# A change to a kernel

A Trainium2 kernel in Tile for eight cores. Each change is traced through the code before it is run; then its result is given, and at the end why.

## The inputs

From the reference program:

~~~python
kernel_name = 'mk_adaln_d1_jaxref_r8_7e6d00'
_drawn_inputs = setup_float32
def setup_float32(seed: int=0):
    np.random.seed(seed)
    _w = jnp.asarray
    def _L0_attn_setup():
        import jax, jax.numpy as jnp
        import numpy as np
        B, S, D = (8, 256, 128)
        EPS = 1e-07
        def _loc_weights(steps):
            idx = jnp.arange(steps)
            location = jnp.abs(idx[None, :] - idx[:, None]).astype(jnp.float32)
            lw = 1.0 / (location + EPS) * (location != 0).astype(jnp.float32)
            return lw
        key = jax.random.key(0)
        kx, kw = jax.random.split(key)
        x = jax.random.normal(kx, (B, S, D), dtype=jnp.float32)
        limit = float(np.sqrt(6.0 / (D + D)))
        W = jax.random.uniform(kw, (D, D), dtype=jnp.float32, minval=-limit, maxval=limit)
        b = jnp.zeros((D,), dtype=jnp.float32)
        return {'x': x, 'W': W, 'b': b}
    _L0_attn_in = _L0_attn_setup()
    def _L0_ffn_setup():
        import jax, jax.numpy as jnp
        import numpy as np
        D_MODEL, D_FF, N_EXPERTS, TOP_K = (128, 512, 8, 2)
        BATCH, SEQ = (2, 256)
        key = jax.random.key(0)
        ks = jax.random.split(key, 10)
        s = 0.02
        return {'x': jax.random.normal(ks[0], (BATCH, SEQ, D_MODEL), jnp.float32), 'Wg': jax.random.normal(ks[1], (D_MODEL, N_EXPERTS), jnp.float32) * s, 'W1': jax.random.normal(ks[2], (N_EXPERTS, D_MODEL, D_FF), jnp.float32) * s, 'b1': jnp.zeros((N_EXPERTS, D_FF), jnp.float32), 'W2': jax.random.normal(ks[3], (N_EXPERTS, D_FF, D_MODEL), jnp.float32) * s, 'b2': jnp.zeros((N_EXPERTS, D_MODEL), jnp.float32), 'Ws1': jax.random.normal(ks[4], (D_MODEL, D_FF), jnp.float32) * s, 'bs1': jnp.zeros((D_FF,), jnp.float32), 'Ws2': jax.random.normal(ks[5], (D_FF, D_MODEL), jnp.float32) * s, 'bs2': jnp.zeros((D_MODEL,), jnp.float32)}
    _L0_ffn_in = _L0_ffn_setup()
    _L0_c = _w((lambda *s: np.random.randn(*s).astype(np.float32) * 0.05)(8, 128))
    _L0_wmod = _w((lambda *s: np.random.randn(*s).astype(np.float32) * 0.05)(128, 6 * 128) * 128 ** (-0.5))
    _d = {'L0_attn_x': _L0_attn_in['x'], 'L0_attn_W': _L0_attn_in['W'], 'L0_attn_b': _L0_attn_in['b'], 'L0_ffn_Wg': _L0_ffn_in['Wg'], 'L0_ffn_W1': _L0_ffn_in['W1'], 'L0_ffn_b1': _L0_ffn_in['b1'], 'L0_ffn_W2': _L0_ffn_in['W2'], 'L0_ffn_b2': _L0_ffn_in['b2'], 'L0_ffn_Ws1': _L0_ffn_in['Ws1'], 'L0_ffn_bs1': _L0_ffn_in['bs1'], 'L0_ffn_Ws2': _L0_ffn_in['Ws2'], 'L0_ffn_bs2': _L0_ffn_in['bs2'], 'L0_c': _L0_c, 'L0_wmod': _L0_wmod}
    _x0 = _d['L0_attn_x']
    _d['L0_attn_x'] = jax.random.normal(jax.random.fold_in(jax.random.key(0), 1), (8, 1024, 128), dtype=_x0.dtype)
    del _x0
    return _d
def setup_float32(seed=0):
    import zlib
    import numpy as np
    out = dict(_drawn_inputs(seed))
    spreads = {'L0_attn_b': (0.0, 0.8),
     'L0_ffn_b1': (0.0, 0.8),
     'L0_ffn_b2': (0.0, 0.462),
     'L0_ffn_bs1': (0.0, 0.8),
     'L0_ffn_bs2': (0.0, 0.336)}
    factors = {'L0_attn_W': 8.0,
     'L0_ffn_Wg': 2.872,
     'L0_ffn_W1': 5.207,
     'L0_ffn_W2': 4.073,
     'L0_ffn_Ws1': 3.706,
     'L0_ffn_Ws2': 2.849}
    for name, (base, spread) in spreads.items():
        noise = np.random.default_rng([zlib.crc32(name.encode()), seed]).standard_normal(out[name].shape)
        drawn = base * np.exp(spread * noise) if base else spread * noise
        out[name] = jnp.asarray(drawn.astype(out[name].dtype))
    for name, factor in factors.items():
        out[name] = (out[name] * factor).astype(out[name].dtype)
    return out
def setup_inputs():
    return {k: jnp.asarray(v).astype(jnp.bfloat16) for k, v in setup_float32(0).items()}
~~~

## The kernel

This version passes the check below.

~~~python
from contextlib import ExitStack
from itertools import chain
import ml_dtypes
import numpy as np
import concourse.bass as bass
from concourse import mybir
from concourse.libnrt import (
    PhysicalAddress,
    get_dma_mask_from_physical,
    logical_to_physical_core_id,
)
F32 = mybir.dt.float32
BF = mybir.dt.bfloat16
I32 = mybir.dt.int32
ALU = mybir.AluOpType
AF = mybir.ActivationFunctionType
ET = mybir.EngineType
EIGHT = ("core_a", "core_b", "hbm")
def input_shard_spec():
    return {"L0_attn_x": (EIGHT, None, None), "L0_c": (EIGHT, None)}
def kernel(tc, ins, outs):
    nc = tc.nc
    out = outs[0]
    x, W, b = ins["L0_attn_x"], ins["L0_attn_W"], ins["L0_attn_b"]
    Wg, W1, b1 = ins["L0_ffn_Wg"], ins["L0_ffn_W1"], ins["L0_ffn_b1"]
    W2, b2 = ins["L0_ffn_W2"], ins["L0_ffn_b2"]
    Ws1, bs1 = ins["L0_ffn_Ws1"], ins["L0_ffn_bs1"]
    Ws2, bs2 = ins["L0_ffn_Ws2"], ins["L0_ffn_bs2"]
    c, wmod = ins["L0_c"], ins["L0_wmod"]
    P = 128
    J = 8
    E = 8
    NQ = 4
    V, G, A, T = nc.vector, nc.gpsimd, nc.scalar, nc.tensor
    with ExitStack() as st:
        cp = st.enter_context(tc.tile_pool(name="const", bufs=1))
        wk = st.enter_context(tc.tile_pool(name="work", bufs=2))
        dp = st.enter_context(tc.tile_pool(name="dram", bufs=2, space=bass.MemoryType.DRAM))
        ps = st.enter_context(tc.tile_pool(name="psum", bufs=2, space=bass.MemoryType.PSUM))
        A.preload_act_table(AF.Tanh)
        K = 2 * J - 1
        dist = np.abs(8 * (np.arange(P)[:, None, None] - np.arange(P)[None, None, :])
                      - (np.arange(K)[None, :, None] - 7)).astype(np.float32)
        table = np.zeros((P, K + 2, P), np.float32)
        table[:, 2:] = (np.float32(1) / (dist + np.float32(1e-7))) * (dist != 0)
        table[:, 0] = np.eye(P)
        table[:, 1] = -np.eye(P)
        cdram = nc.inline_tensor(table.astype(ml_dtypes.bfloat16), name="loc_table")
        cst = cp.tile([P, K + 2, P], BF, name="cst")
        ident, negI = cst[:, 0, :], cst[:, 1, :]
        xt = cp.tile([P, J, P], BF, name="xt")
        xv = x[0].rearrange("(p j) d -> p j d", j=J)
        ccol = cp.tile([P, 1], BF, name="ccol")
        wm = cp.tile([P, 768], BF, name="wm")
        Wsb = cp.tile([P, P], BF, name="Wsb")
        bcol = cp.tile([P, 1], BF, name="bcol")
        nc.sync.dma_start(out=xt[:, 0:4, :], in_=xv[:, 0:4, :])
        nc.scalar.dma_start(out=ccol[:], in_=c.rearrange("o d -> d o"), allow_slow_non_contiguous=True)
        nc.scalar.dma_start(out=wm[:], in_=wmod[:, :])
        nc.sync.dma_start(out=xt[:, 4:8, :], in_=xv[:, 4:8, :])
        nc.sync.dma_start(out=cst[:, 0:11, :], in_=cdram[:, 0:11, :])
        nc.scalar.dma_start(out=Wsb[:], in_=W[:, :])
        nc.scalar.dma_start(out=bcol[:], in_=b.rearrange("(d o) -> d o", o=1), allow_slow_non_contiguous=True)
        nc.sync.dma_start(out=cst[:, 11:, :], in_=cdram[:, 11:, :])
        W1r = cp.tile([P, E + 1, 512], BF, name="W1r")
        W2r = cp.tile([P, E + 1, 4, P], BF, name="W2r")
        Wgr = cp.tile([P, E], BF, name="Wgr")
        b1r = cp.tile([1, E + 1, 512], BF, name="b1r")
        b2r = cp.tile([E + 1, P], BF, name="b2r")
        nc.sync.dma_start(out=Wgr[:], in_=Wg[:, :])
        nc.sync.dma_start(out=W1r[:, 0, :], in_=Ws1[:, :])
        nc.sync.dma_start(out=b1r[:, 0:1, :], in_=bs1.rearrange("(a b f) -> a b f", a=1, b=1))
        nc.sync.dma_start(out=b1r[:, 1:, :], in_=b1.rearrange("(a e) f -> a e f", a=1))
        nc.sync.dma_start(out=W1r[:, 1:5, :], in_=W1[0:4].rearrange("e d f -> d e f"))
        nc.sync.dma_start(out=W1r[:, 5:9, :], in_=W1[4:8].rearrange("e d f -> d e f"))
        nc.sync.dma_start(out=W2r[:, 0, :, :], in_=Ws2.rearrange("(k f) d -> f k d", f=P))
        nc.sync.dma_start(out=b2r[0:E, :], in_=b2[:, :])
        nc.sync.dma_start(out=b2r[E:E + 1, :], in_=bs2.rearrange("(a f) -> a f", a=1))
        for e in range(0, E, 4):
            nc.sync.dma_start(out=W2r[:, 1 + e:5 + e, :, :].rearrange("f e k d -> f (e k) d"),
                              in_=W2[e:e + 4].rearrange("e (k f) d -> f (e k) d", f=P))
        ones = cp.tile([P, P], F32, name="ones")
        zer = cp.tile([P, P], F32, name="zer")
        V.memset(ones[:], 1.0)
        V.memset(zer[:], 0.0)
        mhalf = cp.tile([P, 4], F32, name="mhalf")
        V.memset(mhalf[:], -0.5)
        identf = cp.tile([P, P], F32, name="identf")
        G.affine_select(out=identf[:], in_=ones[:], pattern=[[-1, P]], compare_op=ALU.is_equal,
                        fill=0.0, base=0, channel_multiplier=1)
        sel = cp.tile([E, E, P], BF, name="sel")
        G.tensor_copy(out=sel[:], in_=identf[0:E, 0:E].unsqueeze(2).to_broadcast([E, E, P]))
        M1 = cp.tile([P, P], F32, name="M1")
        G.affine_select(out=M1[:, 0:127], in_=zer[:, 0:127], pattern=[[0, 127]], compare_op=ALU.not_equal,
                        fill=-1.0, base=-127, channel_multiplier=1)
        G.memset(M1[:, 127:128], 0.0)
        G.tensor_tensor(out=M1[:, 0:127], in0=M1[:, 0:127], in1=identf[:, 0:127], op=ALU.add)
        e127 = cp.tile([1, P], BF, name="e127")
        V.memset(e127[:], 0.0)
        V.memset(e127[:, 127:128], 1.0)
        iota8 = cp.tile([P, E], F32, name="iota8")
        G.iota(out=iota8[:], pattern=[[1, E]], base=0, channel_multiplier=0,
               allow_small_or_imprecise_dtypes=True)
        n2s, cms = [], []
        for i in range(2):
            n2 = cp.tile([P, 2, P], F32, name=f"n2_{i}")
            G.memset(n2[:, :, P - 1:P], 1.0)
            n2s.append(n2)
            cm = cp.tile([P, 2, E + 2], BF, name=f"cm_{i}")
            G.memset(cm[:], 1.0)
            cms.append(cm)
        th = cp.tile([P, 1], F32, name="th")
        A.activation(out=th[:], in_=ccol[:], func=AF.Tanh, scale=0.5)
        sg = cp.tile([P, 1], F32, name="sg")
        V.tensor_scalar(out=sg[:], in0=th[:], scalar1=0.5, scalar2=0.5, op0=ALU.mult, op1=ALU.add)
        sl = cp.tile([P, 1], F32, name="sl")
        V.tensor_tensor(out=sl[:], in0=sg[:], in1=ccol[:], op=ALU.mult)
        hiB = cp.tile([P, P], BF, name="hiB")
        loB = cp.tile([P, P], BF, name="loB")
        V.tensor_scalar(out=hiB[:], in0=ones[:], scalar1=sl[:, 0:1], scalar2=None, op0=ALU.mult)
        lo = cp.tile([P, 1], F32, name="lo")
        V.tensor_tensor(out=lo[:], in0=sl[:], in1=hiB[:, 0:1], op=ALU.subtract)
        V.tensor_scalar(out=loB[:], in0=ones[:], scalar1=lo[:, 0:1], scalar2=None, op0=ALU.mult)
        mcp = ps.tile([P, 8], F32, name="mcp", tag="sp")
        cols = [0, 1, 3, 4]
        for n, j in enumerate(cols):
            T.matmul(mcp[:, n:n + 1], lhsT=wm[:, j * P:(j + 1) * P], rhs=hiB[:, 0:1], start=(n == 0), stop=False,
                     skip_group_check=True)
        for n, j in enumerate(cols):
            T.matmul(mcp[:, n:n + 1], lhsT=wm[:, j * P:(j + 1) * P], rhs=loB[:, 0:1], start=False, stop=(n == 3),
                     skip_group_check=True)
        mc = cp.tile([P, 4], F32, name="mc")
        V.tensor_copy(out=mc[:], in_=mcp[:, 0:4])
        V.tensor_scalar(out=mc[:, 1:4:2], in0=mc[:, 1:4:2], scalar1=1.0, scalar2=None, op0=ALU.add)
        sa_c, ca_c, sb_c, cb_c = (mc[:, i:i + 1] for i in range(4))
        def ln_stats(src, n, tag):
            stt = wk.tile([P, n, 6], F32, name="stt", tag=f"stt{tag}")
            mv = wk.tile([P, n, 2], F32, name="mv", tag=f"mv{tag}")
            for i, s in enumerate(src):
                V.bn_stats(out=stt[:, i, :], in_=s)
            for i in range(n):
                V.bn_aggr(out=mv[:, i, :], in_=stt[:, i, :])
            rs = wk.tile([P, n], F32, name="rs", tag=f"rs{tag}")
            V.tensor_scalar(out=rs[:], in0=mv[:, :, 1], scalar1=1e-5, scalar2=None, op0=ALU.add)
            G.tensor_tensor(out=rs[:], in0=rs[:], in1=mhalf[:, 0:n], op=ALU.pow)
            return mv, rs
        n1 = cp.tile([P, J, P], BF, name="n1")
        vt = cp.tile([P, J, P + 1], BF, name="vt")
        V.memset(vt[:, :, P:P + 1], 1.0)
        hT = cp.tile([P, J * P], BF, name="hT")
        xT = cp.tile([P, J * P], BF, name="xT")
        xs = cp.tile([P, J, P], F32, name="xs")
        bc32 = cp.tile([P, 1], F32, name="bc32")
        V.tensor_copy(out=bc32[:], in_=bcol[:])
        for h in range(2):
            js = range(4 * h, 4 * h + 4)
            mv, rs = ln_stats([xt[:, j, :] for j in js], 4, "a")
            for i, j in enumerate(js):
                V.tensor_scalar(out=n1[:, j, :], in0=xt[:, j, :], scalar1=mv[:, i, 0:1], scalar2=rs[:, i:i + 1],
                                op0=ALU.subtract, op1=ALU.mult)
            tp = ps.tile([P, 4, P], BF, name="tp", tag="sp")
            for i, j in enumerate(js):
                T.transpose(tp[:, i, :], n1[:, j, :], ident)
            A.activation(out=hT[:, 512 * h:512 * h + 512], in_=tp[:].rearrange("p a b -> p (a b)"),
                         func=AF.Identity, scale=ca_c, bias=sa_c)
            xp = ps.tile([P, 512], F32, name="xp", tag="sp")
            T.matmul(xp[:], lhsT=Wsb[:], rhs=hT[:, 512 * h:512 * h + 512], start=True, stop=True)
            A.activation(out=xT[:, 512 * h:512 * h + 512], in_=xp[:], func=AF.Identity, bias=bc32[:, 0:1])
        mbp = ps.tile([P, 512], F32, name="mbp", tag="hid")
        for n, w in enumerate((hiB, loB)):
            T.matmul(mbp[:, 0:384], lhsT=w[:], rhs=wm[:, 0:384], start=(n == 0), stop=False, skip_group_check=True)
            T.matmul(mbp[:, 384:512], lhsT=w[:], rhs=wm[:, 640:768], start=False, stop=(n == 1),
                     skip_group_check=True)
        mB = cp.tile([P, 512], F32, name="mB")
        A.copy(out=mB[:], in_=mbp[:])
        g2 = mB[:, 256:512]
        sgn = cp.tile([P, 256], F32, name="sgn")
        mag = cp.tile([P, 256], F32, name="mag")
        V.tensor_scalar(out=sgn[:], in0=g2, scalar1=0.0, scalar2=2.0, op0=ALU.is_ge, op1=ALU.mult)
        A.activation(out=mag[:], in_=mbp[:, 256:512], func=AF.Abs)
        G.tensor_scalar(out=mag[:], in0=mag[:], scalar1=0.25, scalar2=None, op0=ALU.max)
        V.scalar_tensor_tensor(out=g2, in0=sgn[:], scalar=-1.0, in1=mag[:], op0=ALU.add, op1=ALU.mult)
        gaB, gbB = mB[:, 256:384], mB[:, 384:512]
        gvB = cp.tile([P, P], BF, name="gvB")
        V.scalar_tensor_tensor(out=gvB[:], in0=mB[:, 128:256], scalar=1.0, in1=gaB, op0=ALU.add, op1=ALU.mult)
        for h in range(2):
            sl4 = slice(4 * h, 4 * h + 4)
            V.tensor_tensor(out=vt[:, sl4, 0:P], in0=n1[:, sl4, :],
                            in1=gvB[:].unsqueeze(1).to_broadcast([P, 4, P]), op=ALU.mult)
        saB = cp.tile([P, P], F32, name="saB")
        G.tensor_tensor(out=saB[:], in0=mB[:, 0:128], in1=gaB, op=ALU.mult)
        G.tensor_tensor(out=xs[:], in0=xt[:], in1=saB[:].unsqueeze(1).to_broadcast([P, J, P]), op=ALU.add)
        gb16 = cp.tile([P, P], BF, name="gb16")
        G.tensor_copy(out=gb16[:], in_=gbB)
        every = cp.tile([P, NQ, 8, 2 * P], BF, name="every")
        mine = cp.tile([P, J, P], BF, name="mine")
        x2 = cp.tile([P, J, P], F32, name="x2")
        W1p = cp.tile([P, E + 1, 512], BF, name="W1p")
        W2p = cp.tile([P, E + 1, 4, P], BF, name="W2p")
        b2p = cp.tile([E + 1, P], BF, name="b2p")
        Wgf = cp.tile([P, E], F32, name="Wgf")
        def ffn_weights():
            AT32 = cp.tile([P, P], F32, name="AT32")
            AT = cp.tile([P, P], BF, name="AT")
            G.tensor_scalar(out=AT32[:], in0=M1[:], scalar1=cb_c, scalar2=None, op0=ALU.mult)
            G.tensor_copy(out=AT32[:, 127:128], in_=sb_c)
            G.tensor_copy(out=AT[:], in_=AT32[:])
            Wg32 = cp.tile([P, E], F32, name="Wg32")
            V.tensor_copy(out=Wg32[:], in_=Wgr[:])
            gwp = ps.tile([P, E], F32, name="gwp", tag="sp")
            T.matmul(gwp[:], lhsT=AT32[:], rhs=Wg32[:], start=True, stop=True)
            V.tensor_copy(out=Wgf[:], in_=gwp[:])
            for e in range(0, E + 1, 2):
                n = min(2, E + 1 - e)
                wp = ps.tile([P, 2, 512], F32, name="wp", tag="hid")
                for i in range(n):
                    T.matmul(wp[:, i, :], lhsT=AT[:], rhs=W1r[:, e + i, :], start=True, stop=False)
                for i in range(n):
                    T.matmul(wp[:, i, :], lhsT=e127[:], rhs=b1r[:, e + i, :], start=False, stop=True)
                A.copy(out=W1p[:, e:e + n, :], in_=wp[:, 0:n, :])
            G.tensor_tensor(out=b2p[:], in0=b2r[:], in1=gb16[0:E + 1, :], op=ALU.mult)
            for e in range(E + 1):
                G.tensor_tensor(out=W2p[:, e], in0=W2r[:, e], in1=gb16[:].unsqueeze(1).to_broadcast([P, 4, P]),
                                op=ALU.mult)
        def attention(q):
            PT = wk.tile([P, J, 2 * P], BF, name="PT", tag="PT")
            for half in range(2):
                z = wk.tile([P, 4, 2 * P], F32, name="z", tag="z")
                for jp in range(2):
                    j1 = 4 * half + 2 * jp + 1
                    sp = ps.tile([P, 2, 2 * P], F32, name="sp", tag="sp")
                    for i in range(2):
                        jt = j1 - i
                        T.matmul(sp[:, i, :], lhsT=hT[:, jt * P:(jt + 1) * P], rhs=xT[:, 256 * q:256 * q + 256],
                                 start=True, stop=True, skip_group_check=True)
                    k0 = 2 * q - j1 + 7
                    base = cst[:, k0 + 2:k0 + 3, :]
                    lw = bass.AP(base.tensor, base.offset, [base.ap[0], (P, 2), (1, 2 * P)])
                    V.tensor_tensor(out=z[:, 2 * jp:2 * jp + 2, :], in0=sp[:], in1=lw, op=ALU.mult)
                    yield
                A.activation(out=z[:], in_=z[:], func=AF.Tanh)
                A.activation(out=PT[:, 4 * half:4 * half + 4, :], in_=z[:], func=AF.Exp)
                yield
            av = ps.tile([P, 2, P + 1], F32, name="av", tag="av", bufs=1)
            for i in range(2):
                T.matmul(av[:, i, :], lhsT=negI, rhs=vt[:, 2 * q + i, :], start=(i == 0), stop=False,
                         skip_group_check=True)
            for s in range(J):
                jt = s ^ 1
                for i in range(2):
                    T.matmul(av[:, i, :], lhsT=PT[:, s, i * P:(i + 1) * P], rhs=vt[:, jt, :], start=False,
                             stop=(s == J - 1 and i == 1), skip_group_check=True)
            rec = wk.tile([P, 2], F32, name="rec", tag="rec")
            V.tensor_scalar(out=rec[:], in0=av[:, :, P], scalar1=1e-7, scalar2=None, op0=ALU.add)
            V.reciprocal(out=rec[:], in_=rec[:])
            for i in range(2):
                js = 2 * q + i
                V.scalar_tensor_tensor(out=x2[:, js, :], in0=av[:, i, 0:P], scalar=rec[:, i:i + 1],
                                       in1=xs[:, js, :], op0=ALU.mult, op1=ALU.add)
            yield
        hAs, cTs, cBs = {}, {}, {}
        def gate(q):
            js = (2 * q, 2 * q + 1)
            mv, rs = ln_stats([x2[:, j, :] for j in js], 2, "b")
            n2, cm = n2s[q % 2], cms[q % 2]
            for i, j in enumerate(js):
                V.tensor_scalar(out=n2[:, i, 0:P - 1], in0=x2[:, j, 0:P - 1], scalar1=mv[:, i, 0:1],
                                scalar2=rs[:, i:i + 1], op0=ALU.subtract, op1=ALU.mult)
            yield
            tp = ps.tile([P, 2, P], F32, name="tpf", tag="av", bufs=1)
            for i in range(2):
                T.transpose(tp[:, i, :], n2[:, i, :], identf[:])
            nT = wk.tile([P, 2, P], F32, name="nT", tag="nT")
            A.copy(out=nT[:], in_=tp[:])
            hA = wk.tile([P, 2 * P], BF, name="hA", tag="hA", bufs=3)
            V.tensor_copy(out=hA[:], in_=tp[:].rearrange("p a b -> p (a b)"))
            hAs[q] = hA
            yield
            gp = ps.tile([P, 2, E], F32, name="gp", tag="av", bufs=1)
            for i in range(2):
                T.matmul(gp[:, i, :], lhsT=nT[:, i, :], rhs=Wgf[:], start=True, stop=True, skip_group_check=True)
            lg = wk.tile([P, 2, E], F32, name="lg", tag="lg")
            V.tensor_copy(out=lg[:], in_=gp[:])
            mx = wk.tile([P, 2, 8], F32, name="mx", tag="mx")
            ix = wk.tile([P, 2, 8], mybir.dt.uint32, name="ix", tag="ix")
            for i in range(2):
                V.max(out=mx[:, i, :], in_=lg[:, i, :])
            dv = wk.tile([P, 2], F32, name="dv", tag="dv")
            V.tensor_tensor(out=dv[:], in0=mx[:, :, 0], in1=mx[:, :, 1], op=ALU.subtract)
            A.activation(out=dv[:], in_=dv[:], func=AF.Tanh, scale=0.5)
            for i in range(2):
                V.max_index(out=ix[:, i, :], in_max=mx[:, i, :], in_values=lg[:, i, :])
            c1 = wk.tile([P, 2, E], F32, name="c1", tag="c1")
            c2 = wk.tile([P, 2, E], F32, name="c2", tag="c2")
            for k, dst in enumerate((c1, c2)):
                V.tensor_tensor(out=dst[:], in0=iota8[:].unsqueeze(1).to_broadcast([P, 2, E]),
                                in1=ix[:, :, k:k + 1].to_broadcast([P, 2, E]), op=ALU.is_equal)
            w = wk.tile([P, 2, 2], F32, name="w", tag="w")
            for k, sign in enumerate((0.5, -0.5)):
                V.tensor_scalar(out=w[:, :, k], in0=dv[:], scalar1=sign, scalar2=0.5, op0=ALU.mult, op1=ALU.add)
            for k, dst in enumerate((c1, c2)):
                V.tensor_tensor(out=dst[:], in0=dst[:], in1=w[:, :, k:k + 1].to_broadcast([P, 2, E]), op=ALU.mult)
            V.tensor_tensor(out=cm[:, :, 0:E], in0=c1[:], in1=c2[:], op=ALU.add)
            yield
            ctp = ps.tile([E + 1, 2, P], BF, name="ctp", tag="av", bufs=1)
            for i in range(2):
                T.transpose(ctp[:, i, :], cm[:, i, 0:E + 1], ident)
            cT = wk.tile([E + 1, 2, P], BF, name="cT", tag="cT", bufs=3)
            V.tensor_copy(out=cT[:], in_=ctp[:])
            cTs[q] = cT
            cBs[q] = None
            if q > 0:
                cd = dp.tile([E, 2 * P], BF, name="cd", tag="cd")
                cB = wk.tile([P, E, 2 * P], BF, name="cB", tag="cB")
                nc.sync.dma_start(out=cd[:], in_=cT[0:E].rearrange("e a b -> e (a b)"))
                nc.sync.dma_start(out=cB[:].rearrange("p e t -> p (e t)"),
                                  in_=cd[:].rearrange("(o e) t -> o (e t)", o=1).to_broadcast([P, E * 2 * P]))
                cBs[q] = cB
            yield
        ORDER = (0, 3, 1, 2, 6, 4, 5, 7, 8)
        def ffn(q):
            hA, cT, cB = hAs[q], cTs[q], cBs[q]
            y = ps.tile([P, 2, P], F32, name="y", tag="y", bufs=1)
            hcs = {0: hA[:]}
            for n, e in enumerate(ORDER):
                dve = e in (3, 6)
                if cB is not None and dve:
                    hc = hA[:]
                else:
                    if e not in hcs:
                        m = 1 if dve else 2
                        hc2 = wk.tile([P, 2, 2 * P], BF, name="hc2", tag="hc2")
                        if cB is not None:
                            src = cB[:, e - 1:e - 1 + m, :]
                        else:
                            cb = ps.tile([P, 2, 2 * P], F32, name="cb", tag="sp")
                            for i in range(m):
                                T.matmul(cb[:, i, :], lhsT=sel[:, e - 1 + i, :],
                                         rhs=cT[0:E].rearrange("e a b -> e (a b)"), start=True, stop=True,
                                         skip_group_check=True)
                            src = cb[:, 0:m, :]
                        V.tensor_tensor(out=hc2[:, 0:m, :], in0=hA[:].unsqueeze(1).to_broadcast([P, m, 2 * P]),
                                        in1=src, op=ALU.mult)
                        for i in range(m):
                            hcs[e + i] = hc2[:, i, :]
                    hc = hcs[e]
                hp = ps.tile([P, 4, 2 * P], F32, name="hp", tag="hid")
                for f in range(4):
                    T.matmul(hp[:, f, :], lhsT=W1p[:, e, f * P:(f + 1) * P], rhs=hc, start=True, stop=True,
                             skip_group_check=True)
                hd = wk.tile([P, 4, 2 * P], BF, name="hd", tag="hd", bufs=3)
                if not dve:
                    A.activation(out=hd[:], in_=hp[:], func=AF.Relu)
                elif cB is None:
                    V.tensor_scalar(out=hd[:], in0=hp[:], scalar1=0.0, scalar2=None, op0=ALU.max)
                else:
                    V.scalar_tensor_tensor(out=hd[:], in0=hp[:], scalar=0.0,
                                           in1=cB[:, e - 1:e, :].to_broadcast([P, 4, 2 * P]),
                                           op0=ALU.max, op1=ALU.mult)
                if n == 0:
                    for i in range(2):
                        T.matmul(y[:, i, :], lhsT=cT[:, i, :], rhs=b2p[:], start=(i == 0), stop=False,
                                 skip_group_check=True)
                for f in range(4):
                    for i in range(2):
                        T.matmul(y[:, i, :], lhsT=hd[:, f, i * P:(i + 1) * P], rhs=W2p[:, e, f, :], start=False,
                                 stop=(n == E and f == 3 and i == 1), skip_group_check=True)
                yield
            V.tensor_tensor(out=mine[:, 2 * q:2 * q + 2, :], in0=y[:], in1=x2[:, 2 * q:2 * q + 2, :], op=ALU.add)
        ov = out.rearrange("r (p j) d -> p r j d", j=J)
        def phys(node, r):
            return logical_to_physical_core_id(r, node, trn_type="TRN2")
        def send(cc, q):
            for arm in tc.SwitchCoreId([ET.Pool, ET.SP], n=256):
                r = arm.logical % 8
                node = arm.node_id_4
                first = arm.logical - r
                root = phys(node, first)
                if r == 0:
                    inc = sum(bin(get_dma_mask_from_physical(phys(node, first + s), root)).count("1")
                              for s in range(1, 8))
                    nc.sync.dma_start(out=ov[:, 0, 2 * q:2 * q + 2, :], in_=mine[:, 2 * q:2 * q + 2, :])
                    if q == 0:
                        cc.wait_entry_barrier(synchronizes=[every[:]])
                    cc.wait_inc(cc.sems[q], inc, acquire=[every[:, q]])
                    nc.sync.dma_start(out=ov[:, 1:8, 2 * q:2 * q + 2, :].rearrange("p r j d -> p r (j d)"),
                                      in_=every[:, q, 1:8, :])
                else:
                    pa = PhysicalAddress.from_phys(root, node_id=node)
                    cc.remote_dma(every[:, q, r, :], mine[:, 2 * q:2 * q + 2, :].rearrange("p a b -> p (a b)"),
                                  remote_sem=cc.sems[q], pid=pa.pnc, routing_id=pa.rid,
                                  dma_engine_mask=get_dma_mask_from_physical(arm.pa.phys, root))
        with tc.collective(replica_groups=[list(range(8))], shared_outs=[every[:]], sems=NQ) as cc:
            def run(g):
                for _ in g:
                    pass
            def merge(main, back, n_main, n_back):
                done = 0
                for i, _ in enumerate(main):
                    want = -(-(i + 1) * n_back // n_main)
                    while done < want and next(back, True) is None:
                        done += 1
                run(back)
            run(attention(0))
            ffn_weights()
            merge(gate(0), attention(1), 4, 7)
            for q in range(NQ):
                back = []
                if q + 1 < NQ:
                    back.append(gate(q + 1))
                if q + 2 < NQ:
                    back.append(attention(q + 2))
                merge(ffn(q), chain(*back), 9, 11)
                send(cc, q)
~~~

## The check

Each version is built for the chip and then run in the instruction-level simulator with its race detector on. The run must end, and the outputs must be finite and agree with the reference within bounds. A version can fail by a data race, a semaphore race, a deadlock, NaN or inf, wrong values, a read of memory that it has not written, or a refusal by the build. The simulator fills memory that was never written with NaN and refuses most reads of bytes that still belong to an earlier tile. Tile gives a tile its slot at its first write; tiles of one tag take their slots in the order in which the code first writes them, while other ready work may be reordered; a deadlock over slots is found when the kernel is built.

## Change 1, to the kernel above

~~~diff
--- before.py
+++ after.py
@@ -1,5 +1,4 @@
 from contextlib import ExitStack
-from itertools import chain
 import ml_dtypes
 import numpy as np
 import concourse.bass as bass
@@ -121,7 +120,7 @@
         lo = cp.tile([P, 1], F32, name="lo")
         V.tensor_tensor(out=lo[:], in0=sl[:], in1=hiB[:, 0:1], op=ALU.subtract)
         V.tensor_scalar(out=loB[:], in0=ones[:], scalar1=lo[:, 0:1], scalar2=None, op0=ALU.mult)
-        mcp = ps.tile([P, 8], F32, name="mcp", tag="sp")
+        mcp = ps.tile([P, 8], F32, name="mcp", tag="hid", bufs=5)
         cols = [0, 1, 3, 4]
         for n, j in enumerate(cols):
             T.matmul(mcp[:, n:n + 1], lhsT=wm[:, j * P:(j + 1) * P], rhs=hiB[:, 0:1], start=(n == 0), stop=False,
@@ -158,15 +157,15 @@
             for i, j in enumerate(js):
                 V.tensor_scalar(out=n1[:, j, :], in0=xt[:, j, :], scalar1=mv[:, i, 0:1], scalar2=rs[:, i:i + 1],
                                 op0=ALU.subtract, op1=ALU.mult)
-            tp = ps.tile([P, 4, P], BF, name="tp", tag="sp")
+            tp = ps.tile([P, 4, P], BF, name="tp", tag="hid", bufs=5)
             for i, j in enumerate(js):
                 T.transpose(tp[:, i, :], n1[:, j, :], ident)
             A.activation(out=hT[:, 512 * h:512 * h + 512], in_=tp[:].rearrange("p a b -> p (a b)"),
                          func=AF.Identity, scale=ca_c, bias=sa_c)
-            xp = ps.tile([P, 512], F32, name="xp", tag="sp")
+            xp = ps.tile([P, 512], F32, name="xp", tag="hid", bufs=5)
             T.matmul(xp[:], lhsT=Wsb[:], rhs=hT[:, 512 * h:512 * h + 512], start=True, stop=True)
             A.activation(out=xT[:, 512 * h:512 * h + 512], in_=xp[:], func=AF.Identity, bias=bc32[:, 0:1])
-        mbp = ps.tile([P, 512], F32, name="mbp", tag="hid")
+        mbp = ps.tile([P, 512], F32, name="mbp", tag="hid", bufs=5)
         for n, w in enumerate((hiB, loB)):
             T.matmul(mbp[:, 0:384], lhsT=w[:], rhs=wm[:, 0:384], start=(n == 0), stop=False, skip_group_check=True)
             T.matmul(mbp[:, 384:512], lhsT=w[:], rhs=wm[:, 640:768], start=False, stop=(n == 1),
@@ -199,6 +198,7 @@
         W2p = cp.tile([P, E + 1, 4, P], BF, name="W2p")
         b2p = cp.tile([E + 1, P], BF, name="b2p")
         Wgf = cp.tile([P, E], F32, name="Wgf")
+        ORDER = (0, 3, 1, 2, 6, 4, 5, 8, 7)
         def ffn_weights():
             AT32 = cp.tile([P, P], F32, name="AT32")
             AT = cp.tile([P, P], BF, name="AT")
@@ -207,49 +207,53 @@
             G.tensor_copy(out=AT[:], in_=AT32[:])
             Wg32 = cp.tile([P, E], F32, name="Wg32")
             V.tensor_copy(out=Wg32[:], in_=Wgr[:])
-            gwp = ps.tile([P, E], F32, name="gwp", tag="sp")
+            gwp = ps.tile([P, E], F32, name="gwp", tag="hid", bufs=5)
             T.matmul(gwp[:], lhsT=AT32[:], rhs=Wg32[:], start=True, stop=True)
             V.tensor_copy(out=Wgf[:], in_=gwp[:])
-            for e in range(0, E + 1, 2):
-                n = min(2, E + 1 - e)
-                wp = ps.tile([P, 2, 512], F32, name="wp", tag="hid")
-                for i in range(n):
-                    T.matmul(wp[:, i, :], lhsT=AT[:], rhs=W1r[:, e + i, :], start=True, stop=False)
-                for i in range(n):
-                    T.matmul(wp[:, i, :], lhsT=e127[:], rhs=b1r[:, e + i, :], start=False, stop=True)
-                A.copy(out=W1p[:, e:e + n, :], in_=wp[:, 0:n, :])
+            for e in ORDER:
+                wp = ps.tile([P, 512], F32, name="wp", tag="hid", bufs=5)
+                T.matmul(wp[:], lhsT=AT[:], rhs=W1r[:, e, :], start=True, stop=False)
+                T.matmul(wp[:], lhsT=e127[:], rhs=b1r[:, e, :], start=False, stop=True)
+                A.copy(out=W1p[:, e, :], in_=wp[:])
             G.tensor_tensor(out=b2p[:], in0=b2r[:], in1=gb16[0:E + 1, :], op=ALU.mult)
-            for e in range(E + 1):
+            for e in ORDER:
                 G.tensor_tensor(out=W2p[:, e], in0=W2r[:, e], in1=gb16[:].unsqueeze(1).to_broadcast([P, 4, P]),
                                 op=ALU.mult)
-        def attention(q):
-            PT = wk.tile([P, J, 2 * P], BF, name="PT", tag="PT")
-            for half in range(2):
-                z = wk.tile([P, 4, 2 * P], F32, name="z", tag="z")
-                for jp in range(2):
-                    j1 = 4 * half + 2 * jp + 1
-                    sp = ps.tile([P, 2, 2 * P], F32, name="sp", tag="sp")
-                    for i in range(2):
-                        jt = j1 - i
-                        T.matmul(sp[:, i, :], lhsT=hT[:, jt * P:(jt + 1) * P], rhs=xT[:, 256 * q:256 * q + 256],
-                                 start=True, stop=True, skip_group_check=True)
-                    k0 = 2 * q - j1 + 7
-                    base = cst[:, k0 + 2:k0 + 3, :]
-                    lw = bass.AP(base.tensor, base.offset, [base.ap[0], (P, 2), (1, 2 * P)])
-                    V.tensor_tensor(out=z[:, 2 * jp:2 * jp + 2, :], in0=sp[:], in1=lw, op=ALU.mult)
-                    yield
-                A.activation(out=z[:], in_=z[:], func=AF.Tanh)
-                A.activation(out=PT[:, 4 * half:4 * half + 4, :], in_=z[:], func=AF.Exp)
-                yield
-            av = ps.tile([P, 2, P + 1], F32, name="av", tag="av", bufs=1)
-            for i in range(2):
-                T.matmul(av[:, i, :], lhsT=negI, rhs=vt[:, 2 * q + i, :], start=(i == 0), stop=False,
-                         skip_group_check=True)
-            for s in range(J):
+        PTs, avs, hAs, cTs, cBs = {}, {}, {}, {}, {}
+        sps, zs = {}, {}
+        def a_s(q, p, tag="sp", bufs=1):
+            if p == 0:
+                PTs[q] = wk.tile([P, J, 2 * P], BF, name="PT", tag="PT")
+            sp = ps.tile([P, 2, 2 * P], F32, name="sp", tag=tag, bufs=bufs)
+            for i in range(2):
+                jt = 2 * p + 1 - i
+                T.matmul(sp[:, i, :], lhsT=hT[:, jt * P:(jt + 1) * P], rhs=xT[:, 256 * q:256 * q + 256],
+                         start=True, stop=True, skip_group_check=True)
+            sps[q, p] = sp
+        def a_z(q, p):
+            z = wk.tile([P, 2, 2 * P], F32, name="z", tag="z", bufs=3)
+            k0 = 2 * q - 2 * p + 6
+            base = cst[:, k0 + 2:k0 + 3, :]
+            lw = bass.AP(base.tensor, base.offset, [base.ap[0], (P, 2), (1, 2 * P)])
+            V.tensor_tensor(out=z[:], in0=sps[q, p][:], in1=lw, op=ALU.mult)
+            zs[q, p] = z
+        def a_t(q, p):
+            A.activation(out=zs[q, p][:], in_=zs[q, p][:], func=AF.Tanh)
+        def a_e(q, p):
+            A.activation(out=PTs[q][:, 2 * p:2 * p + 2, :], in_=zs[q, p][:], func=AF.Exp)
+        def a_v(q, p):
+            if p == 0:
+                avs[q] = ps.tile([P, 2, P + 1], F32, name="av", tag="av", bufs=1)
+                for i in range(2):
+                    T.matmul(avs[q][:, i, :], lhsT=negI, rhs=vt[:, 2 * q + i, :], start=(i == 0), stop=False,
+                             skip_group_check=True)
+            for s in (2 * p, 2 * p + 1):
                 jt = s ^ 1
                 for i in range(2):
-                    T.matmul(av[:, i, :], lhsT=PT[:, s, i * P:(i + 1) * P], rhs=vt[:, jt, :], start=False,
+                    T.matmul(avs[q][:, i, :], lhsT=PTs[q][:, s, i * P:(i + 1) * P], rhs=vt[:, jt, :], start=False,
                              stop=(s == J - 1 and i == 1), skip_group_check=True)
+        def a_x(q):
+            av = avs[q]
             rec = wk.tile([P, 2], F32, name="rec", tag="rec")
             V.tensor_scalar(out=rec[:], in0=av[:, :, P], scalar1=1e-7, scalar2=None, op0=ALU.add)
             V.reciprocal(out=rec[:], in_=rec[:])
@@ -257,11 +261,10 @@
                 js = 2 * q + i
                 V.scalar_tensor_tensor(out=x2[:, js, :], in0=av[:, i, 0:P], scalar=rec[:, i:i + 1],
                                        in1=xs[:, js, :], op0=ALU.mult, op1=ALU.add)
-            yield
-        hAs, cTs, cBs = {}, {}, {}
         def gate(q):
             js = (2 * q, 2 * q + 1)
             mv, rs = ln_stats([x2[:, j, :] for j in js], 2, "b")
+            yield
             n2, cm = n2s[q % 2], cms[q % 2]
             for i, j in enumerate(js):
                 V.tensor_scalar(out=n2[:, i, 0:P - 1], in0=x2[:, j, 0:P - 1], scalar1=mv[:, i, 0:1],
@@ -270,6 +273,7 @@
             tp = ps.tile([P, 2, P], F32, name="tpf", tag="av", bufs=1)
             for i in range(2):
                 T.transpose(tp[:, i, :], n2[:, i, :], identf[:])
+            yield
             nT = wk.tile([P, 2, P], F32, name="nT", tag="nT")
             A.copy(out=nT[:], in_=tp[:])
             hA = wk.tile([P, 2 * P], BF, name="hA", tag="hA", bufs=3)
@@ -279,6 +283,7 @@
             gp = ps.tile([P, 2, E], F32, name="gp", tag="av", bufs=1)
             for i in range(2):
                 T.matmul(gp[:, i, :], lhsT=nT[:, i, :], rhs=Wgf[:], start=True, stop=True, skip_group_check=True)
+            yield
             lg = wk.tile([P, 2, E], F32, name="lg", tag="lg")
             V.tensor_copy(out=lg[:], in_=gp[:])
             mx = wk.tile([P, 2, 8], F32, name="mx", tag="mx")
@@ -287,14 +292,16 @@
                 V.max(out=mx[:, i, :], in_=lg[:, i, :])
             dv = wk.tile([P, 2], F32, name="dv", tag="dv")
             V.tensor_tensor(out=dv[:], in0=mx[:, :, 0], in1=mx[:, :, 1], op=ALU.subtract)
+            for i in range(2):
+                V.max_index(out=ix[:, i, :], in_max=mx[:, i, :], in_values=lg[:, i, :])
+            yield
             A.activation(out=dv[:], in_=dv[:], func=AF.Tanh, scale=0.5)
-            for i in range(2):
-                V.max_index(out=ix[:, i, :], in_max=mx[:, i, :], in_values=lg[:, i, :])
             c1 = wk.tile([P, 2, E], F32, name="c1", tag="c1")
             c2 = wk.tile([P, 2, E], F32, name="c2", tag="c2")
             for k, dst in enumerate((c1, c2)):
                 V.tensor_tensor(out=dst[:], in0=iota8[:].unsqueeze(1).to_broadcast([P, 2, E]),
                                 in1=ix[:, :, k:k + 1].to_broadcast([P, 2, E]), op=ALU.is_equal)
+            yield
             w = wk.tile([P, 2, 2], F32, name="w", tag="w")
             for k, sign in enumerate((0.5, -0.5)):
                 V.tensor_scalar(out=w[:, :, k], in0=dv[:], scalar1=sign, scalar2=0.5, op0=ALU.mult, op1=ALU.add)
@@ -305,6 +312,7 @@
             ctp = ps.tile([E + 1, 2, P], BF, name="ctp", tag="av", bufs=1)
             for i in range(2):
                 T.transpose(ctp[:, i, :], cm[:, i, 0:E + 1], ident)
+            yield
             cT = wk.tile([E + 1, 2, P], BF, name="cT", tag="cT", bufs=3)
             V.tensor_copy(out=cT[:], in_=ctp[:])
             cTs[q] = cT
@@ -317,56 +325,61 @@
                                   in_=cd[:].rearrange("(o e) t -> o (e t)", o=1).to_broadcast([P, E * 2 * P]))
                 cBs[q] = cB
             yield
-        ORDER = (0, 3, 1, 2, 6, 4, 5, 7, 8)
-        def ffn(q):
-            hA, cT, cB = hAs[q], cTs[q], cBs[q]
-            y = ps.tile([P, 2, P], F32, name="y", tag="y", bufs=1)
-            hcs = {0: hA[:]}
-            for n, e in enumerate(ORDER):
-                dve = e in (3, 6)
-                if cB is not None and dve:
-                    hc = hA[:]
-                else:
-                    if e not in hcs:
-                        m = 1 if dve else 2
-                        hc2 = wk.tile([P, 2, 2 * P], BF, name="hc2", tag="hc2")
-                        if cB is not None:
-                            src = cB[:, e - 1:e - 1 + m, :]
-                        else:
-                            cb = ps.tile([P, 2, 2 * P], F32, name="cb", tag="sp")
-                            for i in range(m):
-                                T.matmul(cb[:, i, :], lhsT=sel[:, e - 1 + i, :],
-                                         rhs=cT[0:E].rearrange("e a b -> e (a b)"), start=True, stop=True,
-                                         skip_group_check=True)
-                            src = cb[:, 0:m, :]
-                        V.tensor_tensor(out=hc2[:, 0:m, :], in0=hA[:].unsqueeze(1).to_broadcast([P, m, 2 * P]),
-                                        in1=src, op=ALU.mult)
-                        for i in range(m):
-                            hcs[e + i] = hc2[:, i, :]
-                    hc = hcs[e]
-                hp = ps.tile([P, 4, 2 * P], F32, name="hp", tag="hid")
-                for f in range(4):
-                    T.matmul(hp[:, f, :], lhsT=W1p[:, e, f * P:(f + 1) * P], rhs=hc, start=True, stop=True,
+        AE, DE = (0, 1, 2, 4, 5, 7), (3, 6, 8)
+        UNITS = []
+        for k in range(6):
+            UNITS += [(AE[k], 0), (AE[k], 1), (DE[k // 2], k % 2)]
+        NU = len(UNITS)
+        LAG = 4
+        hcs, hds, ys = {}, {}, {}
+        def make_hc(q, e0, m):
+            hc2 = wk.tile([P, 2, 2 * P], BF, name="hc2", tag="hc2", bufs=4)
+            if cBs[q] is not None:
+                src = cBs[q][:, e0 - 1:e0 - 1 + m, :]
+            else:
+                cb = ps.tile([P, 2, 2 * P], F32, name="cb", tag="sp", bufs=1)
+                for i in range(m):
+                    T.matmul(cb[:, i, :], lhsT=sel[:, e0 - 1 + i, :], rhs=cTs[q][0:E].rearrange("e a b -> e (a b)"),
+                             start=True, stop=True, skip_group_check=True)
+                src = cb[:, 0:m, :]
+            V.tensor_tensor(out=hc2[:, 0:m, :], in0=hAs[q][:].unsqueeze(1).to_broadcast([P, m, 2 * P]),
+                            in1=src, op=ALU.mult)
+            for i in range(m):
+                hcs[q, e0 + i] = hc2[:, i, :]
+        def mm1(q, u):
+            e, h = UNITS[u]
+            dve = e in DE
+            late = dve and cBs[q] is not None
+            hc = hAs[q][:] if e == 0 or late else hcs[q, e]
+            hp = ps.tile([P, 2, 2 * P], F32, name="hp", tag="hid", bufs=5)
+            for i in range(2):
+                f = 2 * h + i
+                T.matmul(hp[:, i, :], lhsT=W1p[:, e, f * P:(f + 1) * P], rhs=hc, start=True, stop=True,
+                         skip_group_check=True)
+            hd = wk.tile([P, 2, 2 * P], BF, name="hd", tag="hd", bufs=6)
+            if not dve:
+                A.activation(out=hd[:], in_=hp[:], func=AF.Relu)
+            elif not late:
+                V.tensor_scalar(out=hd[:], in0=hp[:], scalar1=0.0, scalar2=None, op0=ALU.max)
+            else:
+                V.scalar_tensor_tensor(out=hd[:], in0=hp[:], scalar=0.0,
+                                       in1=cBs[q][:, e - 1:e, :].to_broadcast([P, 2, 2 * P]),
+                                       op0=ALU.max, op1=ALU.mult)
+            hds[q, u] = hd
+        def mm2(q, u):
+            e, h = UNITS[u]
+            if u == 0:
+                ys[q] = ps.tile([P, 2, P], F32, name="y", tag="y", bufs=1)
+            y, hd = ys[q], hds[q, u]
+            for f in range(2):
+                for i in range(2):
+                    T.matmul(y[:, i, :], lhsT=hd[:, f, i * P:(i + 1) * P], rhs=W2p[:, e, 2 * h + f, :],
+                             start=(u == 0 and f == 0 and i == 0), stop=False, skip_group_check=True)
+            if u == NU - 1:
+                for i in range(2):
+                    T.matmul(y[:, i, :], lhsT=cTs[q][:, i, :], rhs=b2p[:], start=False, stop=(i == 1),
                              skip_group_check=True)
-                hd = wk.tile([P, 4, 2 * P], BF, name="hd", tag="hd", bufs=3)
-                if not dve:
-                    A.activation(out=hd[:], in_=hp[:], func=AF.Relu)
-                elif cB is None:
-                    V.tensor_scalar(out=hd[:], in0=hp[:], scalar1=0.0, scalar2=None, op0=ALU.max)
-                else:
-                    V.scalar_tensor_tensor(out=hd[:], in0=hp[:], scalar=0.0,
-                                           in1=cB[:, e - 1:e, :].to_broadcast([P, 4, 2 * P]),
-                                           op0=ALU.max, op1=ALU.mult)
-                if n == 0:
-                    for i in range(2):
-                        T.matmul(y[:, i, :], lhsT=cT[:, i, :], rhs=b2p[:], start=(i == 0), stop=False,
-                                 skip_group_check=True)
-                for f in range(4):
-                    for i in range(2):
-                        T.matmul(y[:, i, :], lhsT=hd[:, f, i * P:(i + 1) * P], rhs=W2p[:, e, f, :], start=False,
-                                 stop=(n == E and f == 3 and i == 1), skip_group_check=True)
-                yield
-            V.tensor_tensor(out=mine[:, 2 * q:2 * q + 2, :], in0=y[:], in1=x2[:, 2 * q:2 * q + 2, :], op=ALU.add)
+                V.tensor_tensor(out=mine[:, 2 * q:2 * q + 2, :], in0=y[:], in1=x2[:, 2 * q:2 * q + 2, :], op=ALU.add)
         ov = out.rearrange("r (p j) d -> p r j d", j=J)
         def phys(node, r):
             return logical_to_physical_core_id(r, node, trn_type="TRN2")
@@ -391,24 +404,52 @@
                                   remote_sem=cc.sems[q], pid=pa.pnc, routing_id=pa.rid,
                                   dma_engine_mask=get_dma_mask_from_physical(arm.pa.phys, root))
         with tc.collective(replica_groups=[list(range(8))], shared_outs=[every[:]], sems=NQ) as cc:
-            def run(g):
-                for _ in g:
-                    pass
-            def merge(main, back, n_main, n_back):
-                done = 0
-                for i, _ in enumerate(main):
-                    want = -(-(i + 1) * n_back // n_main)
-                    while done < want and next(back, True) is None:
-                        done += 1
-                run(back)
-            run(attention(0))
+            plan = {0: ["g", "s0"], 1: ["z0"], 2: ["g", "t0"], 3: ["g", "e0", "s1"], 4: ["g", "z1"], 5: ["g", "t1"],
+                    6: ["g", "e1"], 7: ["g", "s2"], 8: ["z2"], 9: ["g", "t2"], 10: ["g", "e2", "s3"], 11: ["g", "z3"],
+                    12: ["t3", "v0"], 13: ["e3", "v1"], 14: ["v2"], 16: ["v3"], 17: ["x"]}
+            for p in range(4):
+                a_s(0, p, "hid", 5)
+                a_z(0, p)
+                a_t(0, p)
+                a_e(0, p)
+                a_v(0, p)
+            a_x(0)
             ffn_weights()
-            merge(gate(0), attention(1), 4, 7)
-            for q in range(NQ):
-                back = []
-                if q + 1 < NQ:
-                    back.append(gate(q + 1))
-                if q + 2 < NQ:
-                    back.append(attention(q + 2))
-                merge(ffn(q), chain(*back), 9, 11)
-                send(cc, q)
+            g0 = gate(0)
+            for _ in g0:
+                pass
+            for p in range(4):
+                a_s(1, p)
+                a_z(1, p)
+                a_t(1, p)
+                a_e(1, p)
+            for p in range(4):
+                a_v(1, p)
+            a_x(1)
+            pieces = {"s": a_s, "z": a_z, "t": a_t, "e": a_e, "v": a_v}
+            with tc.manual_schedule(engines={ET.PE, ET.Activation, ET.DVE}):
+                for g in range(NQ * NU + LAG):
+                    q, u = divmod(g, NU)
+                    if u == 0 and q + 1 < NQ:
+                        bg = gate(q + 1)
+                    if q < NQ:
+                        if q == 0:
+                            for e0 in {0: (1, 3), 6: (5,), 12: (7,)}.get(u, ()):
+                                make_hc(0, e0, 2)
+                        else:
+                            for e0, m in {2: ((1, 2),), 7: ((4, 2),), 13: ((7, 1),)}.get(u, ()):
+                                make_hc(q, e0, m)
+                        mm1(q, u)
+                    for w in plan.get(u, ()):
+                        if w == "g":
+                            if q + 1 < NQ:
+                                next(bg)
+                        elif q + 2 < NQ:
+                            if w == "x":
+                                a_x(q + 2)
+                            else:
+                                pieces[w[0]](q + 2, int(w[1]))
+                    if g >= LAG:
+                        mm2(*divmod(g - LAG, NU))
+                        if (g - LAG) % NU == NU - 1:
+                            send(cc, (g - LAG) // NU)
~~~

### Trace

1. Hunks in order.
   - `chain` import goes.
   - `mcp`, `tp`, `xp`, `mbp`, `gwp` all sit in PSUM tag "hid" with `bufs=5`.
   - `ORDER` moves up and ends in 8, 7; the weight loops follow it, with one-bank `wp` tiles.
   - `attention` splits into `a_s`, `a_z`, `a_t`, `a_e`, `a_v`, `a_x`: `z` is [P,2,256] with 3 slots, `sp` has 1 slot.
   - `gate` gets more yields.
   - `ffn` becomes `make_hc` (hc2, 4 slots), `mm1` (hp, hd with 6 slots) and `mm2` (`y`); the `b2p` matmuls move to the end.
   - The driver becomes a `plan` with LAG 4 inside `tc.manual_schedule` on PE, Activation and DVE.

2. PSUM space. The largest "hid" tile is 2·256·4 = 2048 B, one bank: `wp` [P,512] F32 is 2048 B and `tp` in BF is 1024 B. Five for hid, one for sp (`a_s` default, `cb` with `bufs=1`), one for av (2·129·4 = 1032 B), one for y (1024 B): 8 banks of 8. The Trainium skill's PSUM page gives 8 banks of 2 KiB per partition, so this fills PSUM exactly. Every remaining use of a tag names the same `bufs`.

3. SBUF. `z` goes from 2·4096 to 3·2048 B, `hd` stays at 6144 B, `hc2` goes from 2048 to 4096 B. The net change is zero.

4. Does splitting the scores change an index? `k0 = 2 * q - 2 * p + 6` equals the old `2*q - j1 + 7` with `j1 = 2p+1`. The extremes are 0 (q=0, p=3) and 12 (q=3, p=0). The view spans rows k0+2 to k0+4, at most 16, and `cst` has 17 rows. `jt = 2p+1-i` lands in PT slot 2p+i, which `a_v` reads with `jt = s ^ 1`. The same pairs meet.

5. Gate pieces. The yields follow ln_stats, n2, the `tp` transposes, nT/hA, gp, max_index, c1/c2, cm, ctp and cT: ten. The plan has "g" at u = 0, 2, 3, 4, 5, 6, 7, 9, 10, 11: ten. No `next(bg)` runs off the end, and `cTs[q+1]`, `cBs[q+1]` exist after u=11. The first mm1 of q+1 is at u=18.

6. Can the in-order engines deadlock on tag "av", one slot? Within a quarter: `tp` written u3, read u4; `gp` written u5, read u6; `ctp` written u10, read u11; `av` first written by v0 at u12 and last read by `a_x` at u17. The next `tp` is at u3 of the next quarter. Every reader stands in the code before the next writer. Before the loop, `a_x(0)`, the whole of `gate(0)`, then `a_v(1,0)` keep that order too.

7. Tag "sp", one slot: s0 at u0 with z0 at u1; s1 u3 with z1 u4; s2 u7 with z2 u8; s3 u10 with z3 u11. For q=0, `make_hc` adds `cb` at u0, u6 and u12. At u0 two cb tiles are each read by their V.tensor_tensor before s0; at u6 z1 is done and s2 has not begun; at u12 z3 has read. No tile is stranded behind its successor.

8. PT and z. z0 is written u1, `t0` u2, `e0` u3; z3 is written u11, t3 u12, e3 u13. At most one z is live in the loop, against 3 slots. PT(q+2) is first written at e0, u3, and needs PT(q), whose `a_v` was issued earlier. v0 to v3 at u12, 13, 14, 16 follow e0 to e3 (u3, 6, 10, 13); in entry 13 "e3" precedes "v1", which needs only e1.

9. hd and hp. hp is read within its own mm1. `mm2(*divmod(g - LAG, NU))` reads hd(g-4) at g, so five are live after mm1(g), and hd(g) wants the slot of hd(g-6), read at g-2. Six slots suffice.

10. hc2. Units are u0,1 e0; u2 e3; 3,4 e1; 5 e3; 6,7 e2; 8 e6; 9,10 e4; 11 e6; 12,13 e5; 14 e8; 15,16 e7; 17 e8. For q=0 pairs (1,2), (3,4) are made at u0, (5,6) at u6, (7,8) at u12: each before its first use. For q>0 (1,2) comes at u2, (4,5) at u7 and 7 at u13, while 3, 6, 8 take `late` and read hA. The fifth tile, at g=20, reuses a slot whose last use was mm1 at g=7. No missing key arises.

11. Is `y` accumulated correctly? `start=(u == 0 and f == 0 and i == 0)` clears the bank's written-bits once; the i=1 half finds clear bits and overwrites, as the PSUM page describes for a matmul without first_mm. `b2p` is added at unit 17 with `start=False`, stopping at i=1. For q=0 mm2(0,17) runs at g=21, then `mine` reads y; the next y starts at g=22. The slot is free by then. `cT` row 8 is 1 from the memset of `cm`, so the shared bias remains.

12. av: only the negI matmul i=0 starts; other groups opened meanwhile are in other banks, so their clearing cannot touch av's bits.

13. Late experts: `in1=cBs[q][:, e - 1:e, :].to_broadcast([P, 2, 2 * P])` for e=8 reads row 7 of 8. The gate weight is non-negative, so applying it after the ReLU equals scaling hc, whose bias row scales too. in0 is PSUM and in1 SBUF, so only one PSUM input. cB(3), written at q=2, reuses cB(1), last read at g=35; the DMA comes at about g=47.

14. Drain. g runs 0 to 75; at q=4 the guards `q < NQ`, `q+1 < NQ`, `q+2 < NQ` stop everything but mm2(3,14..17), then `send(cc, 3)`. Each send follows the `mine` write for its own q. Could the root's SP wait in send(q-1) block cB(q+1)? It waits only on peers, whose arms send without waiting on the root's later work; each quarter has its own semaphore and its count is unchanged.

15. New readers of weights: both weight loops cover 0 to 8 once, and the `wp` pair accumulates start then stop in its own bank. W1p and W2p are whole before the loop in code order. How `manual_schedule` treats a SwitchCoreId inside it is not shown; the arms name only Pool and SP, outside the listed engines.

16. Weighing. No step gives a fault. The riskiest new access is the one-slot PSUM reuse of av and sp under fixed engine order; z0..z3 and "x" at 17 each precede the next first write. The unseen manual-schedule construct is the remaining doubt, a small chance of deadlock or refusal. The forecast is a pass.

Verdict before the run: it passes the check (chance of passing: 86 in 100).

### Result

The version passed the check.

## Why change 1 passed

A near version deadlocked:

~~~text
concourse.bass_interp.DeadlockException: Deadlock detected!
Tile cb_662 (needed by I-663, InstMatmult from kernel.py::342) is waiting for a slot of tag 'sp' of pool 'psum' (bufs=1); all of that tag's slots are held by sp_654.
If the tiles on a line above must be live at the same time, raise bufs= for their tag or give some of them another tag.
Core 0, ins I-664, InstMatmult from kernel.py::342 deadlocked waiting for instruction I-663, InstMatmult from kernel.py::342 to start in instruction I-664
Core 0, ins I-665, InstTensorTensor from kernel.py::345 deadlocked waiting for instruction I-663, InstMatmult from kernel.py::342 to complete in instruction I-665
[cut]
~~~

From that version to this one:

~~~diff
--- before.py
+++ after.py
@@ -435,5 +435,5 @@
                     if q < NQ:
                         if q == 0:
-                            for e0 in {0: (1, 3), 5: (5,), 11: (7,)}.get(u, ()):
+                            for e0 in {0: (1, 3), 6: (5,), 12: (7,)}.get(u, ()):
                                 make_hc(0, e0, 2)
                         else:
~~~

The tightest place is the one-slot tag "sp". It is shared by the `a_s` score tiles and the `cb` tiles of quarter 0, and `tc.manual_schedule` covers PE, Activation and DVE. In one loop trip `make_hc` comes before the `plan` entries.

Entry 10 ends in "s3" and entry 11 holds "z3", the only reader of that score tile. The line `{0: (1, 3), 6: (5,), 12: (7,)}` makes the last `cb` at u=12, after z3. At u=6, z1 has read (entry 4) and s2 (entry 7) is still to come. At u=0 both `cb` tiles are consumed by their own product before "s0".

The near version made that `cb` at u=11, ahead of z3 in the same trip. The message says `cb_662` waits for the slot held by `sp_654`, and that the product I-665 waits for the matmul I-663. By the code `sp_654` is the s3 tile: in the near version it is the only score tile still unread when a `cb` is made. With DVE kept in code order, z3 stands behind I-665, so the slot is never freed.

The rule comes from the message, `bufs=1`, together with the code's order. By the code, the move from 5 to 6 was not needed, since z1 precedes u=5; that move alone was not run.

On a chip. No chip run of this version is shown, and a pass in the simulator leaves that open.

The trace in hindsight. The forecast was right. Step 7 decided it: it names the shared slot and, for u=12, that "z3 has read", which is exactly what the near version violated at u=11. Steps 5, 6, 8, 9 and 10 recount correctly: ten yields against ten "g" entries, five live `hd` tiles in six slots, and a fifth `hc2` tile at g=20 whose slot was last used at g=7. Step 15 left open how `manual_schedule` treats the core switch inside it; the pass settles that for the build and the simulator.

To carry over. When a hand-ordered schedule shares a one-slot tag between two kinds of tile, list each tile's first write and last read in issue order, including the order within one loop trip. The last read must be issued before any instruction that depends on the next tile on the reader's engine.
